# A change to a kernel

A Trainium2 kernel in raw Bass. Each change is traced through the code before it is run; then its result is given, and at the end why.

## The inputs

From the reference program:

~~~python
kernel_name = 'mk_gnn_resnorm_d1_gnn_r8_5acdc9'
~~~

The reference program's inputs, by name, type and shape:

~~~text
x: float32 [12500, 256]
src: int32 [200000]
dst: int32 [200000]
L0_gnn_Wk: float32 [256, 256]
L0_gnn_bk: float32 [256]
L0_gnn_Wq: float32 [256, 256]
L0_gnn_bq: float32 [256]
L0_gnn_Wv: float32 [256, 256]
L0_gnn_bv: float32 [256]
L0_gnn_Wa: float32 [256, 256]
L0_gnn_ba: float32 [256]
L0_gnn_rel_att: float32 [8, 32, 32]
L0_gnn_rel_msg: float32 [8, 32, 32]
L0_gnn_rel_pri: float32 [8]
L0_gnn_skip: float32 []
~~~

## The kernel

This version passes the check below. Parts that the changes do not touch are left out, as marked.

~~~python
from contextlib import ExitStack
import math
import concourse.bass as bass
from concourse import mybir
ALU = mybir.AluOpType
ACT = mybir.ActivationFunctionType
AX = mybir.AxisListType
F32 = mybir.dt.float32
I32 = mybir.dt.int32
P = 128
G = 17
C = P * G
BIG = 1e30
FAR = float(1 << 22)
EPS = 1e-5
PAIRS = [(g, min(2, G - g)) for g in range(0, G, 2)]
NQ = len(PAIRS)
TGROUPS = [(g, min(4, G - g)) for g in range(0, G, 4)]
NT = len(TGROUPS)
class Chunk:
    def __init__(self, turn, off):
        self.turn, self.off, self.par = turn, off, off % 2
    def done(self, per=1, credit=0, back=0):
        return self.turn * (2 * per) + ((self.off + 1) * per + credit - back)
    def landed(self, per=16):
        return self.turn * per + (self.off // 2 + 1) * per
    def number(self):
        return self.turn * 2 + self.off
    def next(self):
        return Chunk(self.turn, self.off + 1)
    def prev(self):
        return Chunk(self.turn, self.off - 1)
def gnn_program(nc, x, src, dst, Wk, bk, Wq, bq, Wv, bv, Wa, ba, rel_att, rel_msg, rel_pri, skip, out):
    N, D = x.shape
    E = src.shape[0]
    H, DK, _ = rel_att.shape
    HPB = P // DK
    assert D == 2 * P and H * DK == D and H == 8
    W = -(-N // P)
    ROWS = 125
    RC = E // ROWS
    assert ROWS * RC == E and W + 1 <= P
    J = E // C + 1
    SM = 2 * ((W + J + 6) // 2)
    WC = H * (DK + 1)
    WX = WC + H + 1
    assert SM <= 512
    TAIL = 16 * (-(-(4 * C + 16) // 16))
    EP = 1 + E + TAIL
    NPAIR = -(-N // (2 * P))
    PL = NPAIR // 2
    assert NPAIR == 2 * PL + 1
    with ExitStack() as ctx:
        def sb(name, shape, dt=F32):
            return ctx.enter_context(nc.sbuf_tensor(name, shape, dt))
        def sem(name):
            return ctx.enter_context(nc.semaphore(name))
        kv_dram = nc.dram_tensor("kv_rows", (N, 2 * D), F32, kind="Internal").ap()
        src_pad = nc.dram_tensor("src_pad", (EP,), I32, kind="Internal").ap()
        dst_pad = nc.dram_tensor("dst_pad", (EP,), I32, kind="Internal").ap()
        bank = [ctx.enter_context(nc.psum_tensor(f"bank{i}", [P, 512], F32)) for i in range(8)]
# ... lines 62 to 67 left out
        TAILT = ps_small[0:H, 0:P]
        HEADT = ps_small[0:H, P:2 * P]
        CARRYT = [ps_small[:, (k + 2) * P:(k + 3) * P] for k in range(2)]
        NMAX = ps_agg[:, WC:WX]
# ... lines 72 to 83 left out
        bab = sb("bab", [P, D])
        skc = sb("skc", [P, 5])
# ... lines 86 to 132 left out
        xw = sb("xw", [P, 2, D])
        xwT = sb("xwT", [P, D])
        qf = sb("qf", [P, 2, D])
        res = sb("res", [P, 2, D])
# ... lines 137 to 149 left out
        state = sb("state", [P, H, DK + 1])
        part = sb("part", [P, H, DK + 1])
        cell = sb("cell", [P, 16])
        zz = sb("zz", [P, 2, H])
        tn = sb("tn", [P, D])
        tT = sb("tT", [P, D])
        yy = sb("yy", [P, D])
        scratch = sb("scratch", [P, D])
        eps_c = sb("eps_c", [P, 1])
        ln = sb("ln", [P, 9])
        outb = sb("outb", [P, 2, D])
        wts_in = sem("wts_in")
        row_in = sem("row_in")
        drow_in = sem("drow_in")
        pads_in = sem("pads_in")
        consts = sem("consts")
        idm = sem("idm")
        rz = sem("rz")
        pool_step = sem("pool_step")
# ... lines 169 to 185 left out
        idx_in = sem("idx_in")
        xw_in = [sem("xw_in0"), sem("xw_in1")]
        e1_done = sem("e1_done")
        gat = [[sem(f"gat{b}_{q}") for q in range(NQ)] for b in range(2)]
        q_edge = sem("q_edge")
        q_used = sem("q_used")
        oh_dist = sem("oh_dist")
        oh_ready = sem("oh_ready")
        oh_T = sem("oh_T")
        oh_Tc = sem("oh_Tc")
        mask_T = sem("mask_T")
        win_T = sem("win_T")
        win_Tc = sem("win_Tc")
        win_q = sem("win_q")
        q_done = sem("q_done")
        res_done = sem("res_done")
        masks_ready = sem("masks_ready")
        tail_ready = sem("tail_ready")
        tail_T = sem("tail_T")
        across_ready = sem("across_ready")
        carry_T = sem("carry_T")
        d_ready = sem("d_ready")
        ex_ready = sem("ex_ready")
        dab_ready = sem("dab_ready")
        ab_ready = sem("ab_ready")
        w_ready = sem("w_ready")
        agg_done = sem("agg_done")
        agg_read = sem("agg_read")
        tn_ready = sem("tn_ready")
        tn_T = sem("tn_T")
        tn_Tc = sem("tn_Tc")
        y_mm = sem("y_mm")
        yy_ready = sem("yy_ready")
        ln_step = sem("ln_step")
        rs_ready = sem("rs_ready")
        fin_done = sem("fin_done")
        out_done = sem("out_done")
        dstep = sem("dstep")
        def bc(ap, axis, n):
            shape = list(ap.shape)
            return ap.unsqueeze(axis).to_broadcast(shape[:axis] + [n] + shape[axis:])
        def heads(ap):
            dims = " ".join("abc"[:len(ap.shape) - 1])
            return ap.rearrange(f"{dims} (h d) -> {dims} h d", h=H)
        def turns(eng):
            eng.wait_ge(tables, 1)
            return eng.value_load(cnt_i[0:1, 0:1], min_val=1, max_val=SM // 2 - 1)
        N_WTS = 16 * (4 + 4 + HPB + 1 + 2 * HPB)
        N_CONST = 12
        def rows2(t, base):
            d = t.shape[1]
            return bass.AP(t.tensor, base, [[2 * d, P], [d, 2], [1, d]])
        def rows1(t, base):
            return bass.AP(t.tensor, base, [[t.shape[1], P], [1, t.shape[1]]])
        block = ctx.enter_context(nc.Block())
        @block.sync
        def _(sp):
            sp.dma_start(row1[0:1, 0:ROWS], bass.AP(dst.tensor, 0, [[RC, 1], [RC, ROWS]]),
                         allow_slow_non_contiguous=True).then_inc(row_in, 16)
            for k, wm in enumerate((Wk, Wv, Wq, Wa)):
                sp.dma_start(wl[:, k], wm.rearrange("(a p) i -> p a i", p=P)).then_inc(wts_in, 16)
            for k, bm in enumerate((bk, bv, bq, ba)):
                sp.dma_start(bcol[:, k], bm.rearrange("(a p) -> p a", p=P),
                             allow_slow_non_contiguous=True).then_inc(wts_in, 16)
            for q in range(HPB):
                sp.dma_start(pcol[DK * q:DK * q + DK, :],
                             bass.AP(rel_pri.tensor, q, [[0, DK], [HPB, 2]]),
                             allow_slow_non_contiguous=True).then_inc(wts_in, 16)
            sp.dma_start(skc[:, 0:1], bass.AP(skip.tensor, 0, [[0, P], [1, 1]])).then_inc(wts_in, 16)
            sp.wait_ge(rz, 1)
            for k, rm in enumerate((rel_att, rel_msg)):
# ... lines 257 to 267 left out
            def load_tile(t, base):
                sp.wait_ge(x_T, t.done())
                sp.dma_start(xt[:, t.par], rows2(x, base)).then_inc(x_in[t.par], 16)
            def store_tile(t, base):
                sp.wait_ge(kv_add, t.done(credit=2))
                sp.dma_start(rows2(kv_dram, base), kvs[:, t.par]).then_inc(kv_out[t.par], 16)
            STEP = 2 * P * D
# ... lines 275 to 289 left out
            def load_chunk(c, s):
# ... lines 291 to 293 left out
                sp.wait_ge(e1_done, c.done())
                sp.nop(nofuse=True)
                sp.dma_start(dst_l[:, c.par], bass.AP(dst_pad.tensor, first, [[G, P], [1, G + 2]]))\
                    .then_inc(idx_in, 16)
                sp.dma_start(src_l[:, c.par], bass.AP(src_pad.tensor, second, [[G, P], [1, G]]))\
                    .then_inc(idx_in, 16)
                sp.wait_ge(res_done, c.done())
                sp.nop(nofuse=True)
                sp.dma_start(xw[:, c.par], rows1(x, node)).then_inc(xw_in[c.par], 16)
            def store_window(c, s):
                node = sp.value_load(nb_i[0:1, bass.ds(s, 1)], min_val=0, max_val=(N - P) * D)
                sp.wait_ge(fin_done, c.done(credit=1))
                sp.nop(nofuse=True)
                sp.wait_ge(out_done, c.done(per=16, credit=32))
                sp.nop(nofuse=True)
                sp.dma_start(rows1(out, node), outb[:, c.par]).then_inc(out_done, 16)
            load_chunk(Chunk(0, 0), 0)
            load_chunk(Chunk(0, 1), 1)
            with sp.Fori(0, n) as i:
                for b in range(2):
                    c = Chunk(i, b)
                    load_chunk(c.next().next(), 2 * i + b + 2)
                    store_window(c.prev(), 2 * i + b)
            store_window(Chunk(n, -1), 2 * n)
            sp.wait_ge(out_done, n * 32 + 48)
            sp.nop(nofuse=True)
        @block.gpsimd
        def _(pool):
            step = [0]
            def after(ins):
                step[0] += 1
                ins.then_inc(pool_step, 1)
                pool.wait_ge(pool_step, step[0])
# ... lines 327 to 333 left out
            pool.iota(thr[:, 0:1], pattern=[[0, 1]], base=0, channel_multiplier=P,
                      allow_small_or_imprecise_dtypes=True).then_inc(consts, 1)
            pool.iota(thr[:, 1:2], pattern=[[0, 1]], base=0, channel_multiplier=1,
                      allow_small_or_imprecise_dtypes=True).then_inc(consts, 1)
            pool.iota(iota_s[:, :], pattern=[[1, SM]], base=0, channel_multiplier=0,
                      allow_small_or_imprecise_dtypes=True).then_inc(consts, 1)
            pool.iota(iota_c[:, :], pattern=[[C, J]], base=C, channel_multiplier=0,
                      allow_small_or_imprecise_dtypes=True).then_inc(consts, 1)
            pool.iota(iota_n[:, :], pattern=[[1, P]], base=0, channel_multiplier=0,
                      allow_small_or_imprecise_dtypes=True).then_inc(consts, 1)
            after(pool.memset(lower[:, :], 1.0))
            pool.affine_select(out=lower[:, :], in_=lower[:, :], compare_op=ALU.is_gt, fill=0.0,
# ... lines 346 to 371 left out
            def gather(c):
                pool.wait_ge(e1_done, c.done(credit=1))
                pool.nop(nofuse=True)
                for q, (g0, gn) in enumerate(PAIRS):
                    pool.wait_ge(w_ready, c.done(per=NQ, credit=q + 1, back=NQ))
                    pool.nop(nofuse=True)
                    for g in range(g0, g0 + gn):
                        pool.indirect_dma_start(
                            out=kv[:, c.par, g, :], out_offset=None, in_=kv_dram,
                            in_offset=bass.IndirectOffsetOnAxis(ap=gidx[:, c.par, g:g + 1], axis=0),
                            bounds_check=last_row, oob_is_err=False).then_inc(gat[c.par][q], 16)
            gather(Chunk(0, 0))
            with pool.Fori(0, n) as i:
                for b in range(2):
                    gather(Chunk(i, b).next())
        @block.tensor
        def _(pe):
            pe.wait_ge(wts_in, N_WTS)
            pe.wait_ge(consts, N_CONST)
            pe.wait_ge(fold_in, 1)
            for k in range(4):
                for a in range(2):
                    r = rfold[:, k, a] if k < 3 else ident[:, :]
                    for kh in range(2):
                        nc.tensor.matmul(bank[2 * k][:, kh * D + a * P:kh * D + (a + 1) * P],
                                         wl[:, k, a, kh * P:(kh + 1) * P], r, start=True, stop=True)
                    last = nc.tensor.matmul(bank[2 * k + 1][:, a * P:(a + 1) * P], bwide[:, k, a], r,
                                            start=True, stop=True)
                last.then_inc(fold_mm, 1)
            pe.wait_ge(fold_cp, 4)
            pe.wait_ge(tab_in, 1)
            nc.tensor.matmul(bank[0][:, 0:ROWS], ones[0:1, :], rowf[0:1, 0:ROWS], start=True, stop=True)\
                .then_inc(tab_mm, 1)
            pe.wait_ge(tab_in, 2)
            nc.tensor.matmul(bank[1][:, 0:1], diff[:, :], tcol[:, 2:3], start=True, stop=True).then_inc(tab_mm, 1)
            pe.wait_ge(tab_in, 3)
            nc.tensor.matmul(bank[2][:, 0:1], lower[0:W, :], tcol[0:W, 4:5], start=True, stop=True)
# ... lines 409 to 414 left out
            def project(t):
                pe.wait_ge(x_in[t.par], t.landed())
                pe.wait_ge(x_Tc, t.done())
                for j in range(2):
# ... lines 419 to 436 left out
            def window_q_T(c):
                pe.wait_ge(xw_in[c.par], c.landed())
                pe.wait_ge(q_done, c.done(credit=1))
                for kh in range(2):
                    last = nc.tensor.transpose(ps_win[:, kh * P:(kh + 1) * P], xw[:, c.par, kh * P:(kh + 1) * P],
                                               ident[:, :])
                last.then_inc(win_T, 1)
            def window_q_mm(c):
                pe.wait_ge(win_Tc, c.done())
                for kh in range(2):
                    last = nc.tensor.matmul(ps_win[:, D:2 * D], xwT[:, kh * P:(kh + 1) * P], wq[:, kh],
                                            start=(kh == 0), stop=(kh == 1))
                last.then_inc(win_q, 1)
            def spread_q(c, q):
                if q == 0:
                    pe.wait_ge(q_done, c.done(credit=2))
                pe.wait_ge(q_used, c.done(per=NQ, credit=q + 1, back=NQ))
                g0, gn = PAIRS[q]
                if g0 % 4 == 0:
                    pe.wait_ge(oh_Tc, c.done(per=NT, credit=2 + g0 // 4 + 1, back=NT))
                for g in range(g0, g0 + gn):
                    last = nc.tensor.matmul(ps_q[(c.par + q) % 2][:, (g - g0) * D:(g - g0 + 1) * D],
                                            onehotT[:, c.par, g], qf[:, c.par], start=True, stop=True)
                last.then_inc(q_edge, 1)
            def transpose_onehots(c, t):
                g0, gn = TGROUPS[t]
                pe.wait_ge(oh_ready, c.done(per=NT, credit=t + 1, back=NT))
                if t == NT - 1:
                    pe.wait_ge(masks_ready, c.done())
                pe.wait_ge(oh_Tc, c.done(per=NT, credit=t + 1, back=NT))
                for g in range(g0, g0 + gn):
                    last = nc.tensor.transpose(ps_t[(c.par + t) % 2][:, (g - g0) * P:(g - g0 + 1) * P],
                                               onehot[:, c.par, g], ident[:, :])
                if t == NT - 1:
                    for m in range(2):
                        last = nc.tensor.transpose(ps_t[(c.par + t) % 2][0:H, (m + 2) * P:(m + 3) * P],
                                                   mlc[:, m], ident[:, :])
                last.then_inc(oh_T, 1)
            def finish_T(c):
                pe.wait_ge(tn_ready, c.done(credit=1))
                for kh in range(2):
                    last = nc.tensor.transpose(ps_fin[:, kh * P:(kh + 1) * P], tn[:, kh * P:(kh + 1) * P],
                                               ident[:, :])
                last.then_inc(tn_T, 1)
            def finish_mm(c):
                pe.wait_ge(tn_Tc, c.done(credit=1))
                for kh in range(2):
                    last = nc.tensor.matmul(ps_fin[:, D:2 * D], tT[:, kh * P:(kh + 1) * P], wa[:, kh],
                                            start=(kh == 0), stop=(kh == 1))
                last.then_inc(y_mm, 1)
            def aggregate(c, q):
                pe.wait_ge(w_ready, c.done(per=NQ, credit=NQ + q + 1))
                g0, gn = PAIRS[q]
                for g in range(g0, g0 + gn):
                    last = nc.tensor.matmul(ps_agg[:, 0:WX], onehot[:, c.par, g], wv[:, g],
                                            start=(g == 0), stop=(g == G - 1))
                last.then_inc(agg_done, 1)
            c0 = Chunk(0, 0)
            window_q_T(c0)
            window_q_mm(c0)
            window_q_T(c0.next())
            window_q_mm(c0.next())
            for t in range(NT):
                transpose_onehots(c0, t)
            for t in range(3):
                transpose_onehots(c0.next(), t)
            for q in range(NQ):
                spread_q(c0, q)
            n = turns(pe)
            with pe.Fori(0, n) as i:
                for b in range(2):
                    c = Chunk(i, b)
                    prev, next1, next2 = c.prev(), c.next(), c.next().next()
                    spread_q(next1, 0)
                    spread_q(next1, 1)
                    pe.wait_ge(tail_ready, c.done())
                    nc.tensor.transpose(TAILT, bmax[:, :, G - 1], ident[:, :])
                    nc.tensor.transpose(HEADT, bmax[:, :, 0], ident[:, :]).then_inc(tail_T, 1)
                    transpose_onehots(next1, 3)
                    pe.wait_ge(across_ready, c.done())
                    nc.tensor.transpose(CARRYT[0], xs[:, 0:P], ident[:, :])
                    nc.tensor.transpose(CARRYT[1], ys[:, 1:P + 1], ident[:, :]).then_inc(carry_T, 1)
                    transpose_onehots(next1, 4)
                    finish_T(prev)
                    pe.wait_ge(agg_read, c.done())
                    for q in range(NQ):
                        aggregate(c, q)
                        if q == 0:
                            finish_mm(prev)
                        if q + 2 < NQ:
                            spread_q(next1, q + 2)
                        if q == 5:
                            window_q_T(next2)
                        if q == 6:
                            transpose_onehots(next2, 0)
                        if q == 7:
                            window_q_mm(next2)
                            transpose_onehots(next2, 1)
                    transpose_onehots(next2, 2)
            finish_T(Chunk(n, -1))
            finish_mm(Chunk(n, -1))
        @block.scalar
        def _(act):
            act.wait_ge(wts_in, N_WTS)
            nc.scalar.activation(skc[:, 1:2], skc[:, 0:1], ACT.Exp, scale=-1.0).then_inc(skip_exp, 1)
            def copy_xT(t):
                act.wait_ge(x_T, t.done(credit=2))
                act.wait_ge(kv_mm, t.done())
                nc.scalar.activation(xT[:, t.par], bank[0][:, :], ACT.Copy).then_inc(x_Tc, 1)
            with act.Fori(0, PL) as i:
                for b in range(2):
                    copy_xT(Chunk(i, b))
            copy_xT(Chunk(PL, 0))
            def copy_xwT(c):
                act.wait_ge(win_T, c.done())
                nc.scalar.activation(xwT[:, :], ps_win[:, 0:D], ACT.Copy).then_inc(win_Tc, 1)
            def copy_onehotT(c, t):
                g0, gn = TGROUPS[t]
                act.wait_ge(oh_T, c.done(per=NT, credit=t + 1, back=NT))
                src_bank = ps_t[(c.par + t) % 2]
                if t == NT - 1:
                    nc.scalar.activation(mlT[:, c.par], src_bank[0:H, 2 * P:4 * P], ACT.Copy).then_inc(mask_T, 1)
                nc.scalar.activation(onehotT[:, c.par, g0:g0 + gn].rearrange("p g k -> p (g k)"),
                                     src_bank[:, 0:gn * P], ACT.Copy).then_inc(oh_Tc, 1)
            def one_hots(c, t):
                g0, gn = TGROUPS[t]
                for g in range(g0, g0 + gn):
                    last = nc.scalar.activation(onehot[:, c.par, g], iota_n[:, :], ACT.Abs,
                                                bias=rel[:, c.par, g + 1:g + 2])
                last.then_inc(oh_dist, 1)
                act.wait_ge(oh_dist, c.done(per=NT, credit=t + 1, back=NT))
                group = onehot[:, c.par, g0:g0 + gn].rearrange("p g k -> p (g k)")
                nc.scalar.activation(group, group, ACT.Relu, scale=-1.0, bias=ones[:, 0:1]).then_inc(oh_ready, 1)
            def copy_tT(c):
                act.wait_ge(tn_T, c.done(credit=1))
                nc.scalar.activation(tT[:, :], ps_fin[:, 0:D], ACT.Copy).then_inc(tn_Tc, 1)
            def statistics(c):
                act.wait_ge(yy_ready, c.done(credit=1))
                nc.scalar.activation(scratch[:, :], yy[:, :], ACT.Copy, accum_out=ln[:, 0:1]).then_inc(ln_step, 1)
                act.wait_ge(ln_step, c.done(per=4, credit=1))
                nc.scalar.activation(ln[:, 1:2], ln[:, 0:1], ACT.Copy, scale=-1.0 / D).then_inc(ln_step, 1)
                act.wait_ge(ln_step, c.done(per=4, credit=2))
                nc.scalar.activation(scratch[:, :], yy[:, :], ACT.Square, bias=ln[:, 1:2],
                                     accum_out=ln[:, 2:3]).then_inc(ln_step, 1)
                act.wait_ge(ln_step, c.done(per=4, credit=3))
                nc.scalar.activation(ln[:, 3:4], ln[:, 2:3], ACT.Ln, bias=eps_c[:, :], scale=1.0 / D)\
                    .then_inc(ln_step, 1)
                act.wait_ge(ln_step, c.done(per=4, credit=4))
                nc.scalar.activation(ln[:, 4:5], ln[:, 3:4], ACT.Exp, scale=-0.5).then_inc(rs_ready, 1)
            def merge_factors(c):
                act.wait_ge(dab_ready, c.done(credit=1))
                nc.scalar.activation(ab[:, :, :], dab[:, :, :], ACT.Exp).then_inc(ab_ready, 1)
            def weights(c):
                act.wait_ge(d_ready, c.done())
                nc.scalar.activation(heads(wv[:, :, 0:WC])[:, :, :, DK], dexp[:, :, :], ACT.Exp)\
                    .then_inc(ex_ready, 1)
            c0 = Chunk(0, 0)
            copy_xwT(c0)
            copy_xwT(c0.next())
            act.wait_ge(e1_done, c0.done(credit=1))
            for t in range(NT):
                one_hots(c0, t)
                copy_onehotT(c0, t)
            act.wait_ge(e1_done, c0.next().done(credit=1))
            one_hots(c0.next(), 0)
            copy_onehotT(c0.next(), 0)
            one_hots(c0.next(), 1)
            copy_onehotT(c0.next(), 1)
            one_hots(c0.next(), 2)
            n = turns(act)
            with act.Fori(0, n) as i:
                for b in range(2):
                    c = Chunk(i, b)
                    prev, next1, next2 = c.prev(), c.next(), c.next().next()
                    def next_one_hots(c, t):
                        last_q = min(2 * t + 2, NQ)
                        act.wait_ge(agg_done, c.done(per=NQ, credit=last_q, back=NQ))
                        one_hots(c, t)
                    next_one_hots(next1, 3)
                    merge_factors(prev)
                    next_one_hots(next1, 4)
                    copy_onehotT(next1, 2)
                    weights(c)
                    copy_onehotT(next1, 3)
                    copy_tT(prev)
                    copy_onehotT(next1, 4)
                    statistics(prev)
                    act.wait_ge(e1_done, next2.done(credit=1))
                    next_one_hots(next2, 0)
                    next_one_hots(next2, 1)
                    copy_onehotT(next2, 0)
                    copy_xwT(next2)
                    next_one_hots(next2, 2)
                    copy_onehotT(next2, 1)
            merge_factors(Chunk(n, -1))
            copy_tT(Chunk(n, -1))
            statistics(Chunk(n, -1))
        @block.vector
        def _(v):
            step = [0]
            def after(ins):
                step[0] += 1
                ins.then_inc(dve_setup, 1)
                v.wait_ge(dve_setup, step[0])
            v.wait_ge(consts, N_CONST)
            v.wait_ge(wts_in, N_WTS)
            v.wait_ge(rz, 1)
# ... lines 644 to 670 left out
            after(v.tensor_tensor(tcol[:, 0:1], tcol[:, 0:1], tcol[:, 1:2], ALU.add))
            v.memset(outb[:, :, :], 0.0).then_inc(tab_in, 1)
            v.wait_ge(tab_mm, 1)
            after(v.tensor_scalar(cmp[:, 0:ROWS], bank[0][:, 0:ROWS], tcol[:, 0:1], None, ALU.is_lt))
# ... lines 675 to 686 left out
            after(v.tensor_reduce(tcol[:, 11:12], cmp[:, 0:J], AX.X, ALU.add))
            v.tensor_scalar(tcol[:, 4:5], tcol[:, 11:12], 1.0, None, ALU.add).then_inc(tab_in, 1)
            v.wait_ge(tab_mm, 3)
            v.wait_ge(tab_in, 3)
# ... lines 691 to 704 left out
            after(v.tensor_copy(cnt_i[0:1, 0:1], tcol[0:1, 14:15]))
            v.memset(yy[:, :], 0.0).then_inc(tab_in, 1)
            v.wait_ge(tab_mm, 4)
            after(v.tensor_copy(nb_t[:, :], bank[3][:, 0:SM]))
# ... lines 709 to 711 left out
            after(v.memset(nb_i[0:1, 0:1], 0))
            after(v.tensor_scalar(nb_i[0:1, 1:SM + 1], nb_t[0:1, :], float(D), None, ALU.mult))
            after(v.memset(nw_t[:, :], -3 * BIG))
            after(v.tensor_tensor(nw_t[:, 1:SM], nb_t[:, 1:SM], nb_t[:, 0:SM - 1], ALU.is_equal))
            after(v.tensor_scalar(nw_t[:, 1:SM], nw_t[:, 1:SM], 3 * BIG, -3 * BIG, ALU.mult, ALU.add))
            after(v.memset(runs[:, :, :], -BIG))
            after(v.memset(nwc[:, :], 0.0))
            after(v.memset(eps_c[:, :], EPS))
            after(v.memset(mrun[:, :], -BIG))
            after(v.memset(state[:, :, :], 0.0))
            after(v.memset(ab[:, :, :], 0.0))
            after(v.memset(res[:, :, :], 0.0))
            for k, (s, by) in enumerate(((x_T, 2), (x_Tc, 1), (kv_mm, 2), (kv_out[0], 16), (kv_out[1], 16),
                          (kv_add, 2), (e1_done, 1), (q_done, 2), (res_done, 2), (out_done, 32), (w_ready, 2 * NQ), (q_used, 2),
                          (oh_Tc, 2), (agg_done, 2 * NQ))):
                v.memset(cell[:, k:k + 1], 0.0).then_inc(s, by)
            v.memset(cell[:, 15:16], 0.0).then_inc(tables, 1)
            def add_bias(t):
                v.wait_ge(kv_mm, t.done(credit=2))
                v.wait_ge(kv_out[t.par], t.landed())
                for j in range(2):
                    last = v.tensor_tensor(kvs[:, t.par, j], bank[2 + 2 * t.par + j][:, :], bkv[:, :], ALU.add)
                last.then_inc(kv_add, 1)
            with v.Fori(0, PL) as i:
# ... lines 736 to 738 left out
            def lapped(ins):
                count[0] += 1
                ins.then_inc(dstep, 1)
                return count[0]
            def settle(c, k):
                v.wait_ge(dstep, c.done(per=K_DVE, credit=STEPS0 + k, back=K_DVE))
            def dlink(c, ins):
                settle(c, lapped(ins))
            mark = {}
            def edges_a(c):
                v.wait_ge(idx_in, c.done(per=32))
                mark["nbc"] = lapped(v.tensor_copy(nbc[:, :], nb_t[:, bass.ds(c.number(), 1)]))
            def edges_b(c, at):
                settle(at, mark["nbc"])
                mark["rel"] = lapped(v.tensor_scalar(rel[:, c.par], dst_l[:, c.par], nbc[:, :], -1.0,
                                                     ALU.subtract, ALU.mult))
            def edges_c(c, at):
                settle(at, mark["rel"])
                mark["off_w"] = lapped(v.tensor_scalar(off_w[:, :], rel[:, c.par, 1:G + 1], -float(P), FAR,
                                                       ALU.is_le, ALU.mult))
            def edges_d(c, at):
                settle(at, mark["off_w"])
                v.tensor_tensor(gidx[:, c.par], off_w[:, :], src_l[:, c.par], ALU.add).then_inc(e1_done, 1)
            def edges_in(c, at):
                edges_a(c)
                edges_b(c, at)
                edges_c(c, at)
                edges_d(c, at)
            def window_start(c):
                lapped(v.tensor_copy(nwc[:, c.par:c.par + 1], nw_t[:, bass.ds(c.number(), 1)]))
            def masks_a(c):
                p = c.par
                lapped(v.tensor_scalar(headm[:, p, 0], rel[:, p, 1:G + 1], rel[:, p, 1:2], BIG, ALU.is_equal, ALU.mult))
                lapped(v.tensor_scalar(headm[:, p, 1], rel[:, p, 1:G + 1], rel[:, p, G:G + 1], BIG,
                                       ALU.is_equal, ALU.mult))
                mark["same"] = lapped(v.tensor_tensor(same[:, :], rel[:, p, 1:G + 2], rel[:, p, 0:G + 1],
                                                      ALU.is_equal))
            def masks_b(at):
                settle(at, mark["same"])
                mark["ends"] = lapped(v.tensor_tensor(same[:, 0:G + 1:G], same[:, 0:G + 1:G], ends[:, :], ALU.mult))
            def masks_c(c, at):
                settle(at, mark["ends"])
                lapped(v.tensor_scalar(lastedge[:, c.par], same[:, 1:G + 1], -1.0, 1.0, ALU.mult, ALU.add))
                mark["msk"] = lapped(v.tensor_scalar(msk[:, :], same[:, :], BIG, -BIG, ALU.mult, ALU.add))
            def masks_d(c, at):
                settle(at, mark["msk"])
                lapped(v.tensor_scalar(link[:, :], msk[:, 0:G + 1:G], -BIG, None, ALU.add))
                lapped(v.tensor_reduce(one_run[:, :], msk[:, 1:G], AX.X, ALU.min))
                mark["runs"] = lapped(v.tensor_copy(runs[:, c.par, 0:H * G].rearrange("p (h g) -> p h g", h=H)[:, :, 1:G],
                                                    bc(msk[:, 1:G], 1, H)))
            def masks_e(c, at):
                settle(at, mark["runs"])
                lapped(v.tensor_tensor(headm[:, c.par], headm[:, c.par], bc(link[:, :], 2, G), ALU.add))
                v.tensor_scalar(mlc[:, :, :], bc(msk[:, 0:G + 1:G], 2, H), one_run[:, :], None, ALU.add)\
                    .then_inc(masks_ready, 1)
            def window_q_in(c):
                v.wait_ge(win_q, c.done())
                v.tensor_tensor(qf[:, c.par], ps_win[:, D:2 * D], bqb[:, :], ALU.add).then_inc(q_done, 1)
            def residual(c):
                v.wait_ge(xw_in[c.par], c.landed())
                v.scalar_tensor_tensor(out=res[:, c.par], in0=xw[:, c.par], scalar=skc[:, 4:5], in1=bab[:, :],
                                       op0=ALU.mult, op1=ALU.add).then_inc(res_done, 1)
            def multiply(c, q):
                g0, gn = PAIRS[q]
                v.wait_ge(gat[c.par][q], c.landed(per=16 * gn))
                v.wait_ge(q_edge, c.done(per=NQ, credit=q + 1, back=NQ))
                v.tensor_tensor(prod[:, q % 3, 0:gn], kv[:, c.par, g0:g0 + gn, 0:D],
                                ps_q[(c.par + q) % 2][:, 0:gn * D].rearrange("p (g d) -> p g d", d=D),
                                ALU.mult).then_inc(q_used, 1)
            def scores(c, q):
                g0, gn = PAIRS[q]
                v.wait_ge(q_used, c.done(per=NQ, credit=2 + q + 1, back=NQ))
                return lapped(v.tensor_reduce(score[:, :, g0:g0 + gn].rearrange("p h g -> p g h"),
                                              prod[:, q % 3, 0:gn].rearrange("p g (h d) -> p g h d", d=DK),
                                              AX.X, ALU.add))
            def merge_maxima_a(c):
                v.wait_ge(agg_done, c.done(per=NQ, credit=2 * NQ))
                lapped(v.tensor_scalar(m4[:, 1], mrun[:, :], nwc[:, c.par:c.par + 1], None, ALU.add))
                mark["pres"] = lapped(v.tensor_scalar(pres[:, :], NMAX[:, H:H + 1], BIG, -BIG, ALU.mult, ALU.add))
            def merge_maxima_b(at):
                settle(at, mark["pres"])
                dlink(at, v.tensor_scalar(m4[:, 0], NMAX[:, 0:H], pres[:, :], None, ALU.add))
                dlink(at, v.tensor_tensor(mrun[:, :], m4[:, 0], m4[:, 1], ALU.max))
                v.tensor_tensor(dab[:, 0], m4[:, 1], mrun[:, :], ALU.subtract)
                v.tensor_tensor(dab[:, 1], m4[:, 0], mrun[:, :], ALU.subtract).then_inc(dab_ready, 1)
            def merge_a(c):
                v.wait_ge(ab_ready, c.done(credit=1))
                lapped(v.tensor_tensor(state[:, :, :], state[:, :, :], bc(ab[:, 0], 2, DK + 1), ALU.mult))
                v.tensor_tensor(part[:, :, :], heads(ps_agg[:, 0:WC]), bc(ab[:, 1], 2, DK + 1), ALU.mult)\
                    .then_inc(agg_read, 1)
            def merge_b(c, at):
                v.wait_ge(agg_read, c.done(credit=1))
                mark["state"] = lapped(v.tensor_tensor(state[:, :, :], state[:, :, :], part[:, :, :], ALU.add))
            def merge_c(at):
                settle(at, mark["state"])
                mark["zz"] = lapped(v.scalar_tensor_tensor(out=zz[:, 0], in0=state[:, :, DK], scalar=0.0,
                                                           in1=state[:, :, DK], op0=ALU.is_equal, op1=ALU.add))
            def merge_d(at):
                settle(at, mark["zz"])
                mark["1/zz"] = lapped(v.reciprocal(zz[:, 1], zz[:, 0]))
            def merge_e(at):
                settle(at, mark["1/zz"])
                v.tensor_tensor(tn[:, :].rearrange("p (h d) -> p h d", h=H), state[:, :, 0:DK],
                                bc(zz[:, 1], 2, DK), ALU.mult).then_inc(tn_ready, 1)
            def weigh(c, q):
                g0, gn = PAIRS[q]
                if q == 0:
                    v.wait_ge(ex_ready, c.done())
                w4 = heads(wv[:, g0:g0 + gn, 0:WC])
                v.tensor_tensor(w4[:, :, :, 0:DK],
                                kv[:, c.par, g0:g0 + gn, D:2 * D].rearrange("p g (h d) -> p g h d", d=DK),
                                bc(w4[:, :, :, DK], 3, DK), ALU.mult).then_inc(w_ready, 1)
            def finish(c):
                v.wait_ge(y_mm, c.done(credit=1))
                v.wait_ge(out_done, c.done(per=16, credit=16))
                v.scalar_tensor_tensor(out=yy[:, :], in0=ps_fin[:, D:2 * D], scalar=skc[:, 3:4],
                                       in1=res[:, c.par], op0=ALU.mult, op1=ALU.add).then_inc(yy_ready, 1)
            def normalise_a(c):
                v.wait_ge(rs_ready, c.done(credit=1))
                lapped(v.tensor_scalar(ln[:, 5:6], ln[:, 2:3], 1.0 / D, EPS, ALU.mult, ALU.add))
                mark["r2"] = lapped(v.tensor_tensor(ln[:, 6:7], ln[:, 4:5], ln[:, 4:5], ALU.mult))
            def normalise_b(at):
                settle(at, mark["r2"])
                mark["vr2"] = lapped(v.scalar_tensor_tensor(out=ln[:, 7:8], in0=ln[:, 6:7], scalar=-0.5,
                                                            in1=ln[:, 5:6], op0=ALU.mult, op1=ALU.mult))
            def normalise_c(at):
                settle(at, mark["vr2"])
                mark["rstd"] = lapped(v.scalar_tensor_tensor(out=ln[:, 8:9], in0=ln[:, 7:8], scalar=1.5,
                                                             in1=ln[:, 4:5], op0=ALU.add, op1=ALU.mult))
            def normalise_d(c, at):
                settle(at, mark["rstd"])
                v.tensor_scalar(outb[:, c.par], yy[:, :], ln[:, 1:2], ln[:, 8:9], ALU.add, ALU.mult)\
                    .then_inc(fin_done, 1)
            def flat(t):
                return t.rearrange("p h g -> p (h g)")
            def back(t, width, first, n, rows=None):
                return bass.AP(t, first, [[width, rows or t.shape[0]], [-1, n]])
            def maxima(c, at):
                b, prev = c.par, c.prev()
                forward = lapped(v.tensor_tensor_scan(flat(fmax[:, :, :]), runs[:, b, 0:H * G],
                                                      flat(score[:, :, :]), -BIG, ALU.add, ALU.max))
                merge_maxima_a(prev)
                settle(at, forward)
                v.tensor_tensor_scan(back(bmax, H * G, H * G - 1, H * G),
# ... lines 883 to 917 left out
            edges_in(c0, c0)
            edges_in(c0.next(), c0)
            window_start(c0)
            for c in (c0, c0.next()):
                masks_a(c)
                masks_b(c0)
                masks_c(c, c0)
                masks_d(c, c0)
                if c.off == 1:
                    v.wait_ge(mask_T, c0.done())
                masks_e(c, c0)
                window_q_in(c)
            residual(c0)
            def score_groups(c, at, before, between):
                reduced = []
                for q in range(NQ):
                    before(q)
                    if q >= 3:
                        settle(at, reduced[q - 3])
                    multiply(c, q)
                    between(q)
                    if q >= 1:
                        reduced.append(scores(c, q - 1))
                settle(at, scores(c, NQ - 1))
            score_groups(c0, c0, lambda q: None, lambda q: None)
            K_DVE, STEPS0 = 39, count[0]
            n = turns(v)
            with v.Fori(0, n) as i:
                for b in range(2):
                    c = Chunk(i, b)
                    prev, next1, next2 = c.prev(), c.next(), c.next().next()
                    count[0] = 0
                    maxima(c, c)
                    def before(q):
                        weigh(c, q)
                        if q == 0:
                            edges_a(next2)
                        if q == 1:
                            edges_c(next2, c)
                            masks_a(next2)
                        if q == 2:
                            masks_c(next2, c)
                            finish(prev)
                        if q == 3:
                            masks_e(next2, c)
                        if q == 4:
                            v.wait_ge(yy_ready, c.done())
                            residual(next1)
                        if q == 7:
                            normalise_b(c)
                        if q == 8:
                            normalise_d(prev, c)
                    def between(q):
                        if q == 0:
                            edges_b(next2, c)
                            window_start(next1)
                        if q == 1:
                            edges_d(next2, c)
                            masks_b(c)
                        if q == 2:
                            masks_d(next2, c)
                        if q == 6:
                            normalise_a(prev)
                        if q == 7:
                            normalise_c(c)
                        if q == 8:
                            window_q_in(next2)
                    score_groups(next1, c, before, between)
                    assert count[0] == K_DVE, count
            end = Chunk(n, -1)
            at = Chunk(n, 0)
            count[0] = 0
            merge_maxima_a(end)
            merge_maxima_b(at)
            merge_a(end)
            merge_b(end, at)
            merge_c(at)
            merge_d(at)
            merge_e(at)
            finish(end)
            normalise_a(end)
            normalise_b(at)
            normalise_c(at)
            normalise_d(end, at)
NAMES = ["x", "src", "dst", "L0_gnn_Wk", "L0_gnn_bk", "L0_gnn_Wq", "L0_gnn_bq", "L0_gnn_Wv", "L0_gnn_bv",
         "L0_gnn_Wa", "L0_gnn_ba", "L0_gnn_rel_att", "L0_gnn_rel_msg", "L0_gnn_rel_pri", "L0_gnn_skip"]
def kernel(**inputs):
    import numpy as np
    import concourse.bacc as bacc
    from concourse.bass_utils import run_bass_kernel_spmd
    nc = bacc.Bacc("TRN2", target_bir_lowering=False, num_devices=1)
    arrays, args = {}, []
    for name in NAMES:
        a = np.ascontiguousarray(inputs[name])
        a = a.reshape(1) if a.ndim == 0 else a
        arrays[name] = a
        args.append(nc.dram_tensor(name, a.shape, mybir.dt.from_np(a.dtype), kind="ExternalInput").ap())
    out = nc.dram_tensor("result", arrays["x"].shape, F32, kind="ExternalOutput").ap()
    gnn_program(nc, *args, out)
    return run_bass_kernel_spmd(nc, [arrays], core_ids=[0]).results[0]["result"]
~~~

## The check

Each version is built for the chip and then run in the instruction-level simulator with its race detector on. The run must end, and the outputs must be finite and agree with the reference within bounds. A version can fail by a data race, a semaphore race, a deadlock, NaN or inf, wrong values, a read of memory that it has not written, or a refusal by the build. The simulator fills memory that was never written with NaN and refuses most reads of bytes that still belong to an earlier tile.

## Change 1, to the kernel above

~~~diff
--- before.py
+++ after.py
@@ -156,7 +156,7 @@
         yy = sb("yy", [P, D])
         scratch = sb("scratch", [P, D])
         eps_c = sb("eps_c", [P, 1])
-        ln = sb("ln", [P, 9])
+        ln = sb("ln", [P, 10])
         outb = sb("outb", [P, 2, D])
         wts_in = sem("wts_in")
         row_in = sem("row_in")
@@ -198,6 +198,7 @@
         win_Tc = sem("win_Tc")
         win_q = sem("win_q")
         q_done = sem("q_done")
+        x_scaled = sem("x_scaled")
         res_done = sem("res_done")
         masks_ready = sem("masks_ready")
         tail_ready = sem("tail_ready")
@@ -218,6 +219,7 @@
         yy_ready = sem("yy_ready")
         ln_step = sem("ln_step")
         rs_ready = sem("rs_ready")
+        norm_ready = sem("norm_ready")
         fin_done = sem("fin_done")
         out_done = sem("out_done")
         dstep = sem("dstep")
@@ -302,7 +304,7 @@
                 sp.dma_start(xw[:, c.par], rows1(x, node)).then_inc(xw_in[c.par], 16)
             def store_window(c, s):
                 node = sp.value_load(nb_i[0:1, bass.ds(s, 1)], min_val=0, max_val=(N - P) * D)
-                sp.wait_ge(fin_done, c.done(credit=1))
+                sp.wait_ge(fin_done, c.done(credit=2))
                 sp.nop(nofuse=True)
                 sp.wait_ge(out_done, c.done(per=16, credit=32))
                 sp.nop(nofuse=True)
@@ -380,10 +382,20 @@
                             out=kv[:, c.par, g, :], out_offset=None, in_=kv_dram,
                             in_offset=bass.IndirectOffsetOnAxis(ap=gidx[:, c.par, g:g + 1], axis=0),
                             bounds_check=last_row, oob_is_err=False).then_inc(gat[c.par][q], 16)
+            def residual(c):
+                pool.wait_ge(xw_in[c.par], c.landed())
+                pool.wait_ge(win_T, c.done())
+                pool.wait_ge(fin_done, c.done())
+                pool.nop(nofuse=True)
+                pool.tensor_scalar(res[:, c.par], xw[:, c.par], skc[:, 4:5], None, ALU.mult).then_inc(x_scaled, 1)
+                pool.wait_ge(x_scaled, c.done())
+                pool.nop(nofuse=True)
+                pool.tensor_tensor(res[:, c.par], res[:, c.par], bab[:, :], ALU.add).then_inc(res_done, 1)
             gather(Chunk(0, 0))
             with pool.Fori(0, n) as i:
                 for b in range(2):
                     gather(Chunk(i, b).next())
+                    residual(Chunk(i, b))
         @block.tensor
         def _(pe):
             pe.wait_ge(wts_in, N_WTS)
@@ -502,13 +514,12 @@
                 transpose_onehots(c0.next(), t)
             for q in range(NQ):
                 spread_q(c0, q)
+            spread_q(c0.next(), 0)
             n = turns(pe)
             with pe.Fori(0, n) as i:
                 for b in range(2):
                     c = Chunk(i, b)
                     prev, next1, next2 = c.prev(), c.next(), c.next().next()
-                    spread_q(next1, 0)
-                    spread_q(next1, 1)
                     pe.wait_ge(tail_ready, c.done())
                     nc.tensor.transpose(TAILT, bmax[:, :, G - 1], ident[:, :])
                     nc.tensor.transpose(HEADT, bmax[:, :, 0], ident[:, :]).then_inc(tail_T, 1)
@@ -517,21 +528,22 @@
                     nc.tensor.transpose(CARRYT[0], xs[:, 0:P], ident[:, :])
                     nc.tensor.transpose(CARRYT[1], ys[:, 1:P + 1], ident[:, :]).then_inc(carry_T, 1)
                     transpose_onehots(next1, 4)
+                    spread_q(next1, 1)
                     finish_T(prev)
                     pe.wait_ge(agg_read, c.done())
                     for q in range(NQ):
                         aggregate(c, q)
-                        if q == 0:
-                            finish_mm(prev)
                         if q + 2 < NQ:
                             spread_q(next1, q + 2)
+                        if q == 1:
+                            finish_mm(prev)
                         if q == 5:
                             window_q_T(next2)
-                        if q == 6:
                             transpose_onehots(next2, 0)
                         if q == 7:
                             window_q_mm(next2)
                             transpose_onehots(next2, 1)
+                    spread_q(next2, 0)
                     transpose_onehots(next2, 2)
             finish_T(Chunk(n, -1))
             finish_mm(Chunk(n, -1))
@@ -590,6 +602,11 @@
                 act.wait_ge(d_ready, c.done())
                 nc.scalar.activation(heads(wv[:, :, 0:WC])[:, :, :, DK], dexp[:, :, :], ACT.Exp)\
                     .then_inc(ex_ready, 1)
+            def layer_norm(c):
+                act.wait_ge(norm_ready, c.done(credit=1))
+                act.wait_ge(out_done, c.done(per=16, credit=16))
+                nc.scalar.activation(outb[:, c.par], yy[:, :], ACT.Identity, scale=ln[:, 8:9], bias=ln[:, 9:10])\
+                    .then_inc(fin_done, 1)
             c0 = Chunk(0, 0)
             copy_xwT(c0)
             copy_xwT(c0.next())
@@ -628,9 +645,11 @@
                     copy_xwT(next2)
                     next_one_hots(next2, 2)
                     copy_onehotT(next2, 1)
+                    layer_norm(prev)
             merge_factors(Chunk(n, -1))
             copy_tT(Chunk(n, -1))
             statistics(Chunk(n, -1))
+            layer_norm(Chunk(n, -1))
         @block.vector
         def _(v):
             step = [0]
@@ -723,7 +742,7 @@
             after(v.memset(res[:, :, :], 0.0))
             for k, (s, by) in enumerate(((x_T, 2), (x_Tc, 1), (kv_mm, 2), (kv_out[0], 16), (kv_out[1], 16),
                           (kv_add, 2), (e1_done, 1), (q_done, 2), (res_done, 2), (out_done, 32), (w_ready, 2 * NQ), (q_used, 2),
-                          (oh_Tc, 2), (agg_done, 2 * NQ))):
+                          (oh_Tc, 2), (agg_done, 2 * NQ), (fin_done, 1))):
                 v.memset(cell[:, k:k + 1], 0.0).then_inc(s, by)
             v.memset(cell[:, 15:16], 0.0).then_inc(tables, 1)
             def add_bias(t):
@@ -794,10 +813,6 @@
             def window_q_in(c):
                 v.wait_ge(win_q, c.done())
                 v.tensor_tensor(qf[:, c.par], ps_win[:, D:2 * D], bqb[:, :], ALU.add).then_inc(q_done, 1)
-            def residual(c):
-                v.wait_ge(xw_in[c.par], c.landed())
-                v.scalar_tensor_tensor(out=res[:, c.par], in0=xw[:, c.par], scalar=skc[:, 4:5], in1=bab[:, :],
-                                       op0=ALU.mult, op1=ALU.add).then_inc(res_done, 1)
             def multiply(c, q):
                 g0, gn = PAIRS[q]
                 v.wait_ge(gat[c.par][q], c.landed(per=16 * gn))
@@ -850,7 +865,8 @@
                                 bc(w4[:, :, :, DK], 3, DK), ALU.mult).then_inc(w_ready, 1)
             def finish(c):
                 v.wait_ge(y_mm, c.done(credit=1))
-                v.wait_ge(out_done, c.done(per=16, credit=16))
+                v.wait_ge(res_done, c.done(credit=2))
+                v.wait_ge(fin_done, c.done(credit=1))
                 v.scalar_tensor_tensor(out=yy[:, :], in0=ps_fin[:, D:2 * D], scalar=skc[:, 3:4],
                                        in1=res[:, c.par], op0=ALU.mult, op1=ALU.add).then_inc(yy_ready, 1)
             def normalise_a(c):
@@ -865,10 +881,9 @@
                 settle(at, mark["vr2"])
                 mark["rstd"] = lapped(v.scalar_tensor_tensor(out=ln[:, 8:9], in0=ln[:, 7:8], scalar=1.5,
                                                              in1=ln[:, 4:5], op0=ALU.add, op1=ALU.mult))
-            def normalise_d(c, at):
+            def normalise_d(at):
                 settle(at, mark["rstd"])
-                v.tensor_scalar(outb[:, c.par], yy[:, :], ln[:, 1:2], ln[:, 8:9], ALU.add, ALU.mult)\
-                    .then_inc(fin_done, 1)
+                v.tensor_tensor(ln[:, 9:10], ln[:, 1:2], ln[:, 8:9], ALU.mult).then_inc(norm_ready, 1)
             def flat(t):
                 return t.rearrange("p h g -> p (h g)")
             def back(t, width, first, n, rows=None):
@@ -927,7 +942,6 @@
                     v.wait_ge(mask_T, c0.done())
                 masks_e(c, c0)
                 window_q_in(c)
-            residual(c0)
             def score_groups(c, at, before, between):
                 reduced = []
                 for q in range(NQ):
@@ -957,16 +971,13 @@
                             masks_a(next2)
                         if q == 2:
                             masks_c(next2, c)
-                            finish(prev)
                         if q == 3:
                             masks_e(next2, c)
-                        if q == 4:
-                            v.wait_ge(yy_ready, c.done())
-                            residual(next1)
+                            finish(prev)
                         if q == 7:
                             normalise_b(c)
                         if q == 8:
-                            normalise_d(prev, c)
+                            normalise_d(c)
                     def between(q):
                         if q == 0:
                             edges_b(next2, c)
@@ -998,7 +1009,7 @@
             normalise_a(end)
             normalise_b(at)
             normalise_c(at)
-            normalise_d(end, at)
+            normalise_d(at)
 NAMES = ["x", "src", "dst", "L0_gnn_Wk", "L0_gnn_bk", "L0_gnn_Wq", "L0_gnn_bq", "L0_gnn_Wv", "L0_gnn_bv",
          "L0_gnn_Wa", "L0_gnn_ba", "L0_gnn_rel_att", "L0_gnn_rel_msg", "L0_gnn_rel_pri", "L0_gnn_skip"]
 def kernel(**inputs):
~~~

### Trace

1. Hunks in order.
 - `ln` grows from 9 to 10 columns.
 - Semaphores `x_scaled` and `norm_ready` are added.
 - `store_window` waits `fin_done` with credit 2.
 - Pool gets `residual(c)`: it reads `xw`, `skc[:, 4:5]` and `bab`, and writes `res` in two instructions. It is called after each `gather(next)`.
 - PE: `spread_q(·,0)` moves to the prologue and the trip's end; `spread_q(next1,1)` moves behind `transpose_onehots(next1,4)`; `finish_mm(prev)` moves to q==1; `transpose_onehots(next2,0)` moves to q==5.
 - ACT: `layer_norm` writes `outb` at the trip's end and after the loop.
 - DVE: a `fin_done` credit of 1; `residual` removed with its `xw_in` and `yy_ready` waits; `finish` trades its `out_done` wait for `res_done` and `fin_done` and moves from q==2 to q==3; `normalise_d` now writes `ln[:, 9:10]`.

2. Credits. The list had 14 entries, so `fin_done` takes `cell` column 14, while `tables` uses column 15 of 16. No overlap. `x_scaled` starts at 0 and `residual(0)` waits for 1, its own increment.

3. `fin_done` counts, chunks numbered k from -1. After `layer_norm(k)` the value is 1+(k+2) = k+3. `store_window(k)` waits k+1+2 = k+3, exactly its own layer norm: 2 for k=-1, 3 for k=0, and 2n+2 for the last, k=2n-1. `finish(k)` waits k+2, hence `layer_norm(k-1)`; for k=-1 the credit suffices. `residual(m)` waits m+1, hence `layer_norm(m-2)`.

4. Can Pool overwrite `res` while DVE reads it? `residual(0)` needs 1 (credit) and writes `res[0]`, whose earlier memset is settled by `after`. `residual(1)` needs 2, so `layer_norm(-1)` has ended. That came after `norm_ready`, after `rs_ready`, after `finish(-1)`, the reader of `res[1]`. `residual(2)` needs 3 and similarly follows `finish(0)`. In the other direction `finish(0)` waits `res_done` for 3, the credit 2 plus `residual(0)`; the final `finish(2n-1)` waits 2n+2, and Pool makes 2n increments. Both directions hold.

5. Can `xw` be reloaded under a reader? `load_chunk(2)` waits `res_done` for 3. Formerly DVE's `win_q` wait stood between the PE read and that increment. Now `pool.wait_ge(win_T, c.done())` does: `win_T` at least 1 means `window_q_T(0)` has completed. Pool's own read ends before the second instruction, by `x_scaled`, and `xw_in[c.par]` orders the load. For chunks 0 and 1 that value is 16, for chunk 2 it is 32.

6. Who writes `skc[:, 4:5]` and `bab` before Pool? Those lines are left out. DVE formerly read both after setup, and Pool's first `residual` follows `fin_done` at 1, issued last among the DVE credits, after setup's `after` waits. The printed order shows no gap. SBUF operands on GpSimd are legal, and each core keeps its own partitions.

7. `yy`, `ln` and `outb` on ACT. `layer_norm` computes yy·rstd + (-mean·rstd): `ln[:, 1:2]` is -mean by `scale=-1.0 / D`, and `ln[:, 9:10]` is its product with `ln[:, 8:9]`. This equals the old (yy - mean)·rstd. The product is made after `settle(at, mark["rstd"])` and ACT waits `norm_ready`, so columns 8 and 9 are written. Can a next `finish` overwrite `yy`? It waits `fin_done` from step 3, and every later `ln` write follows that `finish`. For `outb`, `layer_norm(k)` waits `out_done` 16(k+2), that is credit 32 plus stores up to k-2, the previous user of that half. `Identity` with per-partition scale and bias is the ordinary ACTIVATE form, and the Trainium skill says cheap functions sit in every table set.

8. The removed early `finish`. At q==2 its `y_mm` wait came before `masks_e(next2)` at q==3, and so covered PE's read of the single `mlc` in `transpose_onehots(next1,4)`. Now `masks_e` precedes `finish`. What orders the overwrite? DVE has passed `multiply(next1,1)` and `multiply(next1,2)`, which wait `q_edge` for `spread_q(next1,1)`. That spread is now issued after `transpose_onehots(next1,4)`. The Trainium skill on TensorE states that matmuls start and complete in program order, so the `q_edge` increment implies the mask transposes ended. With the old position of the spread this would have been open; its move closes it.

9. `spread_q(next2,0)` at the trip's end. It needs `q_done` from `window_q_in(next2)` at `between(8)`, which follows `multiply(next1,8)`, which needs `spread_q(next1,8)`, issued at q==6, and `win_q` from q==7. All are earlier on PE. `q_used` requires `multiply(next1,7)`, and nine pairs being odd, it uses the other `ps_q` bank from q=8. `oh_Tc` requires `copy_onehotT(next2,0)`, fed by q==5 transposes. In the prologue, (0,1) waits `oh_Tc` 8 = credit 2 + 6 copies, `q_used` 10 = 2 + 8 multiplies and `q_done` 4; ACT's and DVE's prologues supply them.

10. Other PE moves. `transpose_onehots(next2,0)` at q==5 waits `oh_ready`, which ACT gives after `aggregate(c,1)` and `statistics(prev)`. That needs `finish(prev)`, which needs `finish_mm(prev)` at q==1. `spread_q(next1,3)`, before it, needs only `multiply(next1,1)`; DVE reaches `finish` after `multiply(next1,2)`. No cycle. Bank: `oh_Tc` waits for the copy two groups back, (next1,3), the earlier user of that `ps_t` bank. `spread_q(next1,1)` needs only `multiply(c,8)` from the previous trip.

11. Cycle through Pool, SP and ACT? `residual(c)` comes after `gather(c+1)`, which needs weighs of chunk c-1, and needs `layer_norm(c-2)`, ACT's trip c-1. SP in trip c blocks on `residual(c)` and then on `layer_norm(c-1)`, late in ACT's trip c. DVE's `edges_a(c+2)` in trip c therefore depends on SP's trip c-1, hence on `layer_norm(c-2)`, which uses only DVE's trip c-1 work. `gather(c+1)`, wanted by DVE's trip c, waits behind `residual(c-1)`, needing `layer_norm(c-3)`. Every edge points backwards. `load_chunk(2n+1)` needs `residual(2n-1)`, Pool's last one.

12. `residual` and `normalise_d` held no `lapped` call, so `K_DVE = 39` stands. The epilogue order on ACT (`statistics`, `layer_norm`) matches DVE's (`finish`, `normalise_d`).

13. Weighing. No fault emerged. The riskiest new access is the `mlc` write by `masks_e` ahead of `finish`, closed by `spread_q(next1, 1)` standing after `transpose_onehots(next1, 4)`; next is `xw`, closed by Pool's `win_T` wait. What remains is unseen setup for `skc` and `bab` and the left-out part of `maxima`. The forecast is that it passes.

Verdict before the run: it passes the check (chance of passing: 85 in 100).

### Result

The version passed the check.

## Why change 1 passed

A near version failed with a data race:

~~~text
RaceCondition: Single-core race (core 0)
WRITE(xw) without proper synchronization with prior op READ(xw) which is PE instruction #423, but this WRITE is only synchronized with PE instructions through #422. The current op is SDMA packets on HWDGE queue of SP (qSPDynamicHW) engines 0,1,2,3,4,5,6,7,8,9,10,11,12,13,14,15 (#134 on engine 0).
Prior Instruction I-729 :  PE Matmult wait:S[q_done]>=2 out=[dt.float32@bank7_set:[[512, 128], [1, 128]]] in=[dt.float32@ident_set:[[128, 128], [1, 128]], dt.float32@xw_set:[[512, 128], [1, 128]]] start_tensor_calc=True stop_tensor_calc=True is_transpose=True tile_size=(128, 128) tile_position=(0, 0) 
[cut]
~~~

From that version to this one:

~~~diff
--- before.py
+++ after.py
@@ -385,4 +385,5 @@
             def residual(c):
                 pool.wait_ge(xw_in[c.par], c.landed())
+                pool.wait_ge(win_T, c.done())
                 pool.wait_ge(fin_done, c.done())
                 pool.nop(nofuse=True)
~~~

The place most easily broken is the reuse of `xw`. `load_chunk` waits `res_done` and then starts the DMA into `xw[:, c.par]`, so `res_done` must also mean that PE's `window_q_T` has finished reading that half. In the earlier kernel DVE raised `res_done`, and its `residual(c0)` stood behind `window_q_in(c0)`, whose `v.wait_ge(win_q, c.done())` covers the PE transposes.

Change 1 moves `residual` to Pool, where that order is lost. The line that restores it is `pool.wait_ge(win_T, c.done())`, since `win_T` is raised by the last transpose of `window_q_T`.

The near version lacks exactly that line. Its message names a PE transpose reading `xw` and an SP DMA writing it. The read waits `q_done` at 2, which is `window_q_T(c0)`; the write is likely `load_chunk` for chunk 2. For chunk 0 the other waits in `residual` are `xw_in`, a `fin_done` of 1, which the setup memset supplies, and Pool's own `x_scaled`; none of them orders the PE read. For later chunks, `residual(m)` waits for `layer_norm(m-2)`, which ACT issues behind `copy_xwT(m+1)` and its `win_T` wait, so by the code only chunk 0 was exposed (not run separately).

The deciding rule comes from the message: a DMA write must be ordered after every earlier read of the same bytes.

On a chip. No chip run of this version is shown, and a pass in the simulator leaves that open.

The trace in hindsight. Step 5 decided it: it found the `win_q` order that left with DVE's `residual` and the `win_T` wait that replaces it, which the near version's race confirms.

Step 8 has one false claim: "With the old position of the spread this would have been open". Before `masks_e` at q==3, DVE has also passed `multiply(next1, 2)`, whose `q_edge` wait needs `spread_q(next1, 2)`. PE issues that after `aggregate(c, 0)`, hence after `transpose_onehots(next1, 4)`, wherever `spread_q(next1, 1)` stands. `mlc` was closed either way, so step 13's ranking of it as riskiest overstates it.

The pass settles the doubts of steps 6 and 13 about left-out setup and `maxima` for the simulator.

To carry over. When work that raises a buffer-free semaphore moves to another engine, list the waits that preceded it on the old engine, check that every other reader of the buffer is still covered, and test the first chunk apart, where an initial credit can satisfy the remaining waits.
